# A change to a kernel

A Trainium2 kernel in raw Bass. Each change is traced through the code before it is run; then its result is given, and at the end why.

## The inputs

From the reference program:

~~~python
kernel_name = 'mk_gnn_preln_d2_gnn_r32_a3cde5'
~~~

The reference program's inputs, by name, type and shape:

~~~text
x: float32 [3125, 128]
src: int32 [100000]
dst: int32 [100000]
edge_weight: float32 [100000]
L0_gnn_ln1_g: float32 [128]
L0_gnn_ln1_b: float32 [128]
L0_gnn_W_head: float32 [128, 128]
L0_gnn_W_tail: float32 [128, 128]
L0_gnn_W_ent: float32 [128, 128]
L0_gnn_attn: float32 [1, 8, 16]
L0_gnn_ln2_g: float32 [128]
L0_gnn_ln2_b: float32 [128]
L0_gnn_W_ff1: float32 [512, 128]
L0_gnn_b_ff1: float32 [512]
L0_gnn_W_ff2: float32 [128, 512]
L0_gnn_b_ff2: float32 [128]
L1_gnn_W0: float32 [128, 128]
L1_gnn_b0: float32 [128]
L1_gnn_W1: float32 [128, 128]
L1_gnn_b1: float32 [128]
L1_gnn_W2: float32 [128, 128]
L1_gnn_b2: float32 [128]
~~~

## The kernel

This version passes the check below. Parts that the changes do not touch are left out, as marked.

~~~python
from contextlib import ExitStack
import concourse.bass as bass
from concourse import mybir
F32 = mybir.dt.float32
BF16 = mybir.dt.bfloat16
I32 = mybir.dt.int32
ALU = mybir.AluOpType
ACT = mybir.ActivationFunctionType
AX = mybir.AxisListType
P = 128
N_NODES = 3125
N_EDGES = 100000
F = 128
BN = 125
NB = N_NODES // BN
HEADS, HD = 8, 16
D_FF = 4 * F
FFC = D_FF // P
HOPS, ALPHA, SLOPE, EPS = 5, 0.15, 0.2, 1e-5
LAYERS = 3
TILES = -(-N_EDGES // P)
CHUNKS = 16
ITEM_COUNT = N_EDGES // P + NB
G = 4
SLOTS = 4
PER_ITER = G * SLOTS
ITEMS = -(-ITEM_COUNT // PER_ITER) * PER_ITER
ITERS = ITEMS // PER_ITER
GROUPS = ITERS * SLOTS
CI = ITEMS // CHUNKS
L = CI * P
GB = -(-GROUPS // P)
KB = -(-ITEMS // P)
BANK = 512
BPB = BANK // F
BANKS = -(-NB // BPB)
BIG = 1e30
PAD_ITEMS = ITEMS - ITEM_COUNT
FULL_ITERS = ITERS - PAD_ITEMS
assert PAD_ITEMS < CI and CI == ITERS
AHEAD = SLOTS - 1
TABLES = HOPS - 1
WN = 5
WINDOWS = N_NODES // WN
WPB = BN // WN
WIN_ITEM_COUNT = N_EDGES // P + WINDOWS
BG = 2
BUILD_HOPS = HOPS - 1
KW = -(-WIN_ITEM_COUNT // P)
WIN_ITEMS = KW * P
BUILD_ITERS = WIN_ITEMS // (BUILD_HOPS * SLOTS * BG)
CELL = NB * WN
assert CELL == BN
ROW = P
WIN_SPARE = SLOTS * BG
RING = 5
assert FULL_ITERS < BUILD_ITERS < ITERS
assert WINDOWS * WN == N_NODES and WPB * WN == BN and BUILD_ITERS * BUILD_HOPS * SLOTS * BG == WIN_ITEMS
NEXT_BANK = (5, 6, 5, 6, 7)
assert NB % RING == 0 and len(NEXT_BANK) == RING
KEY = 32
assert KEY > NB
ROUND = 1.5 * 2.0 ** 23
PROJ = [(q // 2 * BANKS + q % 2 * BPB, min(NB, q // 2 * BANKS + (BPB if q % 2 == 0 else BANKS))) for q in range(7)]
assert PROJ[0][0] == 0 and PROJ[-1][1] == NB and all(p[1] == q[0] for p, q in zip(PROJ, PROJ[1:])) and 2 * BPB - 1 == BANKS
SCANS = 4
EXP_PARTS = 3
RADIX_BITS = 6
RADIX = 1 << RADIX_BITS
SORT_PASSES = 2
assert N_NODES + BN < RADIX ** SORT_PASSES
W_SUMS = (NB + 1) * F
MASKS = 9
assert PER_ITER == CHUNKS and ITEMS % CHUNKS == 0 and CHUNKS * HEADS == P and NB * BN == N_NODES
assert W_SUMS + NB + 1 <= BANKS * BANK and BANKS < 8
def bank_buckets(k):
    return k * BPB, min(NB, (k + 1) * BPB)
PARTS = ((0, (BANKS + 1) // 2), ((BANKS + 1) // 2, BANKS))
def part_buckets(part):
    return part[0] * BPB, min(NB, part[1] * BPB)
def gnn_stack(nc, a, out):
    ctx = ExitStack()
    with ctx:
        def sb(name, shape, dt=F32):
            return ctx.enter_context(nc.sbuf_tensor(name, shape, dt))
        def sem(name):
            return ctx.enter_context(nc.semaphore(name))
        def dram(name, shape, dt=F32):
            return nc.dram_tensor(name, shape, dt, kind="Internal").ap()
        tab_he = dram("tab_he", (N_NODES, 2 * F))
        edge_fe = dram("edge_fe", (P, ITEMS, F))
        tab_f = dram("tab_f", (N_NODES, F))
        FIELDS = ("src", "dst", "edge_weight")
# ... lines 94 to 102 left out
        ps = ctx.enter_context(nc.psum_tensor("ps", [P, 8 * BANK], F32))
        def bank(k, n=BANK):
            return ps[:, k * BANK:k * BANK + n]
        small = bank(7)
# ... lines 107 to 117 left out
        iota_bn = iota_p[:, 0:BN]
# ... lines 119 to 137 left out
        target = sb("target", [1, WIN_ITEMS], I32)
# ... lines 139 to 156 left out
        U = sb("U", [P, 3 * L])
# ... lines 158 to 160 left out
        KEY_MAIN = L - P
# ... lines 162 to 164 left out
        def part(n):
            at[0] += n
            assert at[0] <= 3 * L
            return U[:, at[0] - n:at[0]]
# ... lines 169 to 194 left out
        def sort_part(*shape):
            n = shape[0] if len(shape) == 1 else shape[0] * shape[1]
            sort_at[0] += n
            assert sort_at[0] <= 2 * NB * F
            v = U[:, sort_at[0] - n:sort_at[0]]
            return v if len(shape) == 1 else v.rearrange("p (t c) -> p t c", c=shape[1])
# ... lines 201 to 210 left out
        s_lower = sort_part(P)
        win_all = U[:, 0:3 * WIN_ITEMS].rearrange("p (k n) -> p k n", k=KW)
        win_src, win_dst, win_wt = (win_all[:, :, n * P:(n + 1) * P] for n in range(3))
        win_bkt = U[:, 3 * WIN_ITEMS:4 * WIN_ITEMS].rearrange("p (k e) -> p k e", e=P)
        win_rows = [win_src, win_bkt, win_dst, win_wt]
        win_to = [win_src, win_bkt, win_dst, raw[:].rearrange("p (k e) -> p k e", e=P)]
        win_tmp = [U[:, 3 * WIN_ITEMS + k * WINDOWS:3 * WIN_ITEMS + (k + 1) * WINDOWS] for k in range(3)]
        assert 4 * WIN_ITEMS <= 2 * NB * F and 3 * WIN_ITEMS + 3 * WINDOWS <= 2 * NB * F and 3 * F + 2 * D_FF <= WIN_ITEMS
        cols_at = 2 * NB * F
        assert 4 * WIN_ITEMS <= (NB + 1) * F + NB * BN
        win_p, win_b, win_dd, win_same = (U[:, cols_at + k * WIN_ITEMS:cols_at + (k + 1) * WIN_ITEMS] for k in range(4))
        win_w = raw
        wrow = na.rearrange("p b f -> p (b f)")[:, 0:WIN_ITEMS]
        wtmp = na.rearrange("p b f -> p (b f)")[0:1, WIN_ITEMS:2 * WIN_ITEMS]
        gap_f = gap[:].bitcast(F32)
        gap_at = [0]
        def gap_part(s_, j, n):
            gap_at[0] += s_ * j * n
            return gap_f[:, gap_at[0] - s_ * j * n:gap_at[0]].rearrange("p (s j n) -> p s j n", s=s_, j=j)
        hot_p = gap_part(2, BG, P)
        prod = gap_part(2, BG, CELL)
        win_acc = gap_part(SLOTS, BG, ROW)
        spare0 = gap_part(1, 1, WIN_SPARE)[0:1, 0, 0, :]
        dinv_row = gap_f[:, 0:N_NODES]
        wide = WPB * ROW
        ex_flat = ex_it[:].rearrange("p i h -> p (i h)")
        ring = [ex_flat[:, 0:wide], ex_flat[:, wide:2 * wide], fe_a[:].rearrange("p b f -> p (b f)")[:, 0:wide],
                x_sb.rearrange("p b f -> p (b f)")[:, 0:wide], ga_flat[:, 0:wide]]
        def cells_of(u):
            return ring[u][0:BN].rearrange("p (w n) -> p w n", n=ROW)[:, :, 0:CELL].rearrange(
                "p w (b d) -> p w b d", b=NB)
        turned_q = hot_flat[:, 0:RING * BN].rearrange("p (u n) -> p u n", n=BN)
        win_counted = sem("win_counted")
        win_summed = sem("win_summed")
        win_known = sem("win_known")
        win_rows_in = sem("win_rows_in")
        win_rows_ready = sem("win_rows_ready")
        win_turned = sem("win_turned")
        win_cols = sem("win_cols")
        win_out = sem("win_out")
        wrow_in = sem("wrow_in")
        cols_in = sem("cols_in")
        targets_ready = sem("targets_ready")
        pool_link = sem("pool_link")
        prod_ready = sem("prod_ready")
        cell_sums = sem("cell_sums")
        acc_ready = sem("acc_ready")
        acc_out = [sem(f"acc_out{k}") for k in range(SLOTS)]
        hops_done = sem("hops_done")
        sum_link = sem("sum_link")
        dinv_ready = sem("dinv_ready")
        dinv_out = sem("dinv_out")
        dinv_in = sem("dinv_in")
        adj_in = [sem(f"adj_in{u}") for u in range(RING)]
        loops_in = sem("loops_in")
        conv_done = sem("conv_done")
        conv_scaled = sem("conv_scaled")
        conv_out = sem("conv_out")
        next_done = sem("next_done")
        next_out = sem("next_out")
# ... lines 271 to 357 left out
        def staged_before(s):
            return GROUPS + AHEAD + (s - 1) * GROUPS
        def got_at(s, r, k, r0):
            if k < SLOTS - 1:
                return r * (16 * G) + 16 * G * (ITERS * s + 1)
            skipped = PAD_ITEMS * s
            if r0 < FULL_ITERS:
                return r * (16 * G) + 16 * (G * (ITERS * s + 1) - skipped)
            return r * (16 * (G - 1)) + 16 * (G * ITERS * s - skipped + FULL_ITERS + G - 1)
        def cut(*at):
            return list(zip(at[:-1], at[1:]))
        def msgs_before(s):
            return GROUPS + 1 + 2 * s * GROUPS
        def item_of(r, k, ahead=0):
            return r * PER_ITER + (k + ahead) * G
        def win_item(s, r, k, j=0):
            return r * (SLOTS * BG) + ((s - 1) * BUILD_ITERS * SLOTS * BG + k * BG + j)
        def steps_before(s):
            return (s - 1) * BUILD_ITERS * SLOTS
        WIN_COUNT_AT, WIN_GATHER_AT, WIN_ROWS_AT, WIN_TURN_AT, WIN_OUT_AT = 8, 14, 22, 26, 31
        KEY_LOAD_AT, KEY_AT, KEY_AT2 = 33, 36, 39
        WHY_BOUNDED = "a count of the NB bounds at or below the item"
        WHY_WINDOWS = "a window or a spare row after them"
        def buckets_of(pe, i):
            _, b = nc.values_load_multi_w_load_instructions(bucket_row[0:1, bass.ds(i, G)], engines=(pe.engine,),
                                                            min_val=0, max_val=NB,
                                                            skip_runtime_bounds_check_because=WHY_BOUNDED)
            return b
        def proj_view(q, col):
            k, n = q % 2 * BPB, PROJ[q][1] - PROJ[q][0]
            return ps[0:BN, k * BANK:(k + n) * BANK].rearrange("p (k n) -> p k n", n=BANK)[:, :, col * F:(col + 1) * F]
        def turned_rows(v):
            return ps[:, (4, 6, 0)[v] * BANK:(4, 6, 0)[v] * BANK + KB * P]
        def nodes_of(table):
            return table.rearrange("(b p) f -> p b f", p=BN)
        LOADS = 3 + 3 + LAYERS + 6 + LAYERS
        block = ctx.enter_context(nc.Block())
        @block.sync
        def _(sp):
            in_rows = {n: a[n][0:TILES * P].rearrange("(p t) -> p t", p=P) for n in FIELDS}
            sp.dma_start(dst_all, in_rows["dst"]).then_inc(dst_in, 16)
            sp.dma_start(dst_next, a["dst"][1:TILES * P + 1].rearrange("(p t) -> p t", p=P)).then_inc(dst_in, 16)
            for k, n in enumerate(FIELDS):
                of = a[n] if n != "edge_weight" else a[n].bitcast(I32)
                sp.dma_start(srt[:, k, :], of[0:TILES * P].rearrange("(t e) -> t e", e=P)).then_inc(edges_copied, 16)
            sp.dma_start(h0[0:BN], nodes_of(a["x"])).then_inc(x_in, 16)
# ... lines 404 to 412 left out
            loads += [(b_gcn[:, k:k + 1], a[f"L1_gnn_b{k}"].rearrange("(p o) -> p o", o=1)) for k in range(LAYERS)]
            assert len(loads) == LOADS
            for to, of in loads:
                sp.dma_start(to, of, allow_slow_non_contiguous=True).then_inc(consts_in, 16)
# ... lines 417 to 446 left out
            sp.dma_start(nodes_of(tab_he[:, F:2 * F]), x_sb[0:BN]).then_inc(table_out, 16)
            for r0, r1 in cut(0, WIN_OUT_AT, KEY_LOAD_AT, FULL_ITERS, ITERS):
                if r0 == WIN_OUT_AT:
                    sp.wait_ge(win_known, 1)
# ... lines 451 to 453 left out
                    for n in range(3):
                        sp.dma_start(cols_d[:, n * WIN_ITEMS:(n + 1) * WIN_ITEMS].rearrange("p (k e) -> p k e", e=P),
                                     win_to[n]).then_inc(win_out, 16)
                if r0 == KEY_LOAD_AT:
                    sp.wait_ge(key_out, 16 * steps)
                    sp.wait_ge(win_out, 64)
                    for c in range(CHUNKS):
# ... lines 461 to 463 left out
                        sp.dma_start(key_last[c * HEADS:(c + 1) * HEADS, :],
                                     own[KEY_MAIN:L].partition_broadcast(HEADS)).then_inc(key_in, 16)
                with sp.Fori(r0, r1) as r:
                    for k in range(SLOTS):
                        sp.wait_ge(got[k], got_at(0, r, k, r0))
                        sp.dma_start(edge_fe[:, bass.ds(item_of(r, k), G), :],
                                     ga_wide[:, k, :, F:2 * F]).then_inc(stored[k], 16)
            sp.wait_ge(shares_ready, EXP_PARTS)
            for k in range(SLOTS):
                sp.wait_ge(stored[k], 16 * (ITERS + (k == SLOTS - 1)))
            with sp.Fori(0, ITERS) as r:
                for k in range(SLOTS):
                    sp.wait_ge(groups_done, r * SLOTS + (k + 1))
                    sp.dma_start(ga[:, k], edge_fe[:, bass.ds(item_of(r, k), G), :]).then_inc(loaded[k], 16)
            for k in range(SLOTS):
                sp.sem_inc(acc_out[k], 16 * BG)
            sp.wait_ge(targets_ready, 1)
            for n in range(HOPS):
                if n:
                    with sp.Fori(0, BUILD_ITERS) as r:
                        for k in range(SLOTS):
                            _, to = nc.values_load_multi_w_load_instructions(
                                target[0:1, bass.ds(win_item(n, r, k), BG)], engines=(sp.engine,), min_val=0,
                                max_val=WINDOWS + WIN_SPARE - 1, skip_runtime_bounds_check_because=WHY_WINDOWS)
                            sp.wait_ge(acc_ready, r * SLOTS + (steps_before(n) + k + 2))
                            for j in range(BG):
                                sp.dma_start(adj[:, bass.ds(to[j], 1), :].rearrange("p w c -> p (w c)"),
                                             win_acc[:, k, j, :]).then_inc(acc_out[k], 16)
                if n < HOPS - 1:
                    for k in range(BANKS):
                        b0, b1 = bank_buckets(k)
                        sp.wait_ge(sums_out, n * BANKS + k + 1)
                        sp.dma_start(nodes_of(tab_f)[:, b0:b1], na[0:BN, b0:b1]).then_inc(table_out, 16)
            for k in range(SLOTS):
                sp.wait_ge(acc_out[k], 16 * BG * (BUILD_HOPS * BUILD_ITERS + 1))
            sp.wait_ge(dinv_ready, 1)
            sp.dma_start(dinv_d.rearrange("(b p) -> p b", p=BN), dinv[0:BN],
                         allow_slow_non_contiguous=True).then_inc(dinv_out, 16)
            buckets_d = adj[:, 0:WINDOWS, :].rearrange("p (q w) c -> p q (w c)", q=NB)
            def load_bucket(u, q):
                sp.dma_start(ring[u], buckets_d[:, bass.ds(q, 1), :].rearrange("p q c -> p (q c)")
                             ).then_inc(adj_in[u], 16)
            sp.wait_ge(hops_done, 1)
            for u in range(RING):
                if u == 3:
                    sp.wait_ge(dinv_out, 16)
                    sp.dma_start(dinv_row, dinv_d.partition_broadcast(P)).then_inc(dinv_in, 16)
# ... lines 511 to 514 left out
            for n in range(LAYERS):
                last = n == LAYERS - 1
                if not last:
                    passes = [(0, NB // RING - 1, RING), (NB // RING - 1, NB // RING, RING - NB)]
                else:
                    passes = [(0, NB // RING - 1, RING)]
                for r0, r1, ahead in passes:
                    with sp.Fori(r0, r1) as r:
                        for u in range(RING):
                            sp.wait_ge(conv_done, r * RING + (n * NB + u + 1))
# ... lines 525 to 532 left out
        def _(pool):
# ... lines 534 to 569 left out
            for k in range(KB):
                pool.indirect_dma_start(row_all[:, k, :], None, tiles,
                                        bass.IndirectOffsetOnAxis(ap=item_t[:, k:k + 1], axis=0)).then_inc(rows_in, 16)
            def gather_pass(before, table, to, r0=0, r1=ITERS):
                with pool.Fori(r0, r1) as r:
                    for k in range(SLOTS):
                        pool.wait_ge(staged, r * SLOTS + (before + k + 1))
                        pool.sem_inc(begun, 1)
                        for j in range(G - (k == SLOTS - 1 and r0 >= FULL_ITERS)):
                            pool.indirect_dma_start(
                                to[:, k, j, :], None, table,
                                bass.IndirectOffsetOnAxis(ap=stage[:, k, j:j + 1], axis=0)).then_inc(got[k], 16)
# ... lines 582 to 589 left out
            links = [0]
            def chain(ins):
                links[0] += 1
                ins.then_inc(pool_link, 1)
                pool.wait_ge(pool_link, links[0])
            g = nc.gpsimd
# ... lines 596 to 610 left out
            chain(g.tensor_tensor(of_steps[1], of_steps[1], spares, ALU.add))
            g.tensor_copy(target[:], wtmp).then_inc(targets_ready, 1)
            for s in range(1, HOPS):
                pool.wait_ge(table_out, 16 * (2 + s * BANKS))
# ... lines 615 to 617 left out
        def _(act):
            def std(n, part=(0, BANKS)):
                c0, c1 = part_buckets(part)
                act.wait_ge(var_ready, n)
                nc.scalar.activation(stat[0:BN, 2, c0:c1], stat[0:BN, 1, c0:c1], ACT.Sqrt).then_inc(std_ready, 1)
            def turn_out(n, part):
                for k in range(*part):
                    b0, b1 = bank_buckets(k)
                    act.wait_ge(turned, n * BANKS + k + 1)
                    nc.scalar.copy(hT[:, b0 * BN:b1 * BN], bank(k, (b1 - b0) * BN)).then_inc(turned_out, 1)
            def stage_group(r, k, ahead=0):
                to = (k + ahead) % SLOTS
                nc.scalar.copy(stage[:, to, :], src_it[:, bass.ds(item_of(r, k, ahead), G)]).then_inc(staged, 1)
            def stage_pass(s):
                with act.Fori(0, ITERS) as r:
                    for k in range(SLOTS):
                        act.wait_ge(groups_done, r * SLOTS + (s * GROUPS + k + 1))
                        stage_group(r, k)
# ... lines 636 to 651 left out
            nc.scalar.copy(item_deg.rearrange("p k n g -> p k (n g)"), ps[:, 0:GB * BANK].rearrange(
                "p (k n) -> p k n", n=BANK)[:, :, 0:BN * G]).then_inc(item_degs_out, 1)
            act.wait_ge(logs_ready, 1)
            nc.scalar.activation(log_deg[0:BN], log_deg[0:BN], ACT.Ln).then_inc(logs_ready, 1)
            def score_groups(r0, r1):
                with act.Fori(r0, r1) as r:
                    for k in range(SLOTS):
                        act.wait_ge(hot_turned, r * SLOTS + (k + 1))
                        nc.scalar.copy(hot_t[:, k % 2], bank(k % 2)[0:BN].rearrange("p (g e) -> p g e", g=G)
                                       ).then_inc(hot_t_out, 1)
                        act.wait_ge(scores_done, r * SLOTS + (SLOTS + k))
                        act.wait_ge(stored[(k + AHEAD) % SLOTS], r * 16 + 16)
                        stage_group(r, k, AHEAD)
# ... lines 665 to 692 left out
            act.dma_start(wrow, win_d.partition_broadcast(P)).then_inc(wrow_in, 16)
            act.dma_start(U[:, cols_at:cols_at + 3 * WIN_ITEMS], cols_d).then_inc(cols_in, 16)
            for s in range(1, HOPS):
                stage_pass(s)
# ... lines 697 to 717 left out
            for n in range(LAYERS):
                with act.Fori(0, NB // RING) as r:
                    for u in range(RING):
                        act.wait_ge(conv_scaled, r * RING + (n * NB + u + 1))
                        nc.scalar.activation(turned_q[:, u, :], turned_q[:, u, :],
                                             ACT.Relu if n < LAYERS - 1 else ACT.Identity,
                                             bias=b_gcn[:, n:n + 1]).then_inc(conv_out, 1)
        @block.tensor
        def _(pe):
            def clear(banks):
                for k in banks:
                    nc.tensor.matmul(bank(k), zeros[:, 0:P], zeros[:], start=True, stop=False, skip_group_check=True)
            def sum_pass(s):
                for r0, r1 in ((0, BUILD_ITERS), (BUILD_ITERS, ITERS)) if s else ((0, ITERS),):
                    sum_groups(s, r0, r1, s > 0 and r0 == 0)
            def sum_groups(s, r0, r1, building):
                with pe.Fori(r0, r1) as r:
                    for k in range(SLOTS):
                        if building:
                            pe.wait_ge(prod_ready, r * SLOTS + (steps_before(s) + k + 1))
                            pe.wait_ge(acc_ready, r * SLOTS + (steps_before(s) + k + 1))
                            for j in range(BG):
                                mm = nc.tensor.matmul(ps[:, 7 * BANK + j * CELL:7 * BANK + (j + 1) * CELL],
                                                      hot_p[:, k % 2, j, :], prod[:, k % 2, j, :],
                                                      start=True, stop=True)
                            mm.then_inc(cell_sums, 1)
                        buckets = buckets_of(pe, item_of(r, k))
                        pe.wait_ge(msgs_ready, r * (2 * SLOTS) + (msgs_before(s) + 2 * (k + 1)))
                        for j, b in enumerate(buckets):
                            if s == 1:
                                nc.tensor.matmul(ps[0:BN, bass.ds(b + W_SUMS, 1)], hot[:, k, j, :],
                                                 w_it[:, bass.ds(r * PER_ITER + (k * G + j), 1)],
                                                 start=False, stop=False, skip_group_check=True)
                            mm = nc.tensor.matmul(ps[0:BN, bass.ds(b * F, F)], hot[:, k, j, :], ga[:, k, j, :],
                                                  start=False, stop=False, skip_group_check=True)
                        mm.then_inc(groups_done, 1)
            def turn(n, rows_, part):
                pe.wait_ge(h_ready, len(PARTS) * n + PARTS.index(part) + 1)
                for k in range(*part):
                    b0, b1 = bank_buckets(k)
                    for b in range(b0, b1):
                        t = nc.tensor.transpose(bank(k)[:, (b - b0) * BN:(b - b0 + 1) * BN], rows_[0:BN, b, :],
                                                ident[0:BN, 0:BN])
                    t.then_inc(turned, 1)
            pe.sem_inc(groups_done, SLOTS)
            pe.sem_inc(hots_used, SLOTS)
            pe.wait_ge(masks_set, MASKS)
            pe.wait_ge(zeros_set, 3)
            pe.wait_ge(counted, 1)
            nc.tensor.matmul(small[:, 0:NB + 1], ones[:], thr[:, 1, :], start=True, stop=True).then_inc(summed, 1)
            pe.wait_ge(order_known, 1)
            with pe.If(pe.value_load(disorder[0:1, 0:1], min_val=0, max_val=TILES * P) != 0):
                pe.wait_ge(sort_masks, 3)
                for n in range(SORT_PASSES):
# ... lines 772 to 799 left out
            for q, (b0, b1) in enumerate(PROJ):
# ... lines 801 to 803 left out
                for b in range(b0, b1):
                    mm = nc.tensor.matmul(bank(q % 2 * BPB + b - b0, 3 * F)[0:BN], hT[:, b * BN:(b + 1) * BN], w_qkv[:],
                                          start=True, stop=True)
                mm.then_inc(proj_done, 1)
            pe.wait_ge(proj_out, 2 * len(PROJ))
            pe.wait_ge(tails_out, 2 * len(PROJ))
# ... lines 810 to 821 left out
            for k in range(GB * G):
                mm = nc.tensor.matmul(small[0:BN, 0:NB], item_deg[:, k // G, :, k % G], grp_hot[:, k, :],
                                      start=(k == 0), stop=(k == GB * G - 1))
            mm.then_inc(degs_ready, 1)
            pe.wait_ge(scaled, 1)
            pe.wait_ge(bucket_in, 16)
            def score_groups(r0, r1):
                with pe.Fori(r0, r1) as r:
                    for k in range(SLOTS):
# ... lines 831 to 837 left out
                        for j, b in enumerate(buckets):
                            mm = nc.tensor.matmul(bank(2 + k % 2)[:, j * F:(j + 1) * F], hot_t[:, k % 2, j, :],
                                                  nb_pad[0:BN, bass.ds(b, 1), :].rearrange("p b f -> p (b f)"),
                                                  start=True, stop=True)
                        mm.then_inc(tails_ready, 1)
            score_groups(0, WIN_COUNT_AT)
            pe.wait_ge(win_counted, 1)
# ... lines 845 to 891 left out
            for part_ in PARTS:
# ... lines 893 to 896 left out
                for q in range(*part_):
# ... lines 898 to 907 left out
                    for b in range(b0, b1):
                        for c in range(FFC):
                            mm = nc.tensor.matmul(bank(4 + q % 2)[0:BN, (b - b0) * F:(b - b0 + 1) * F],
                                                  ffa[:, c, (b - b0) * BN:(b - b0 + 1) * BN], ff2_t[:, c, :],
                                                  start=(c == 0), stop=(c == FFC - 1))
                    mm.then_inc(ff2_done, 1)
            for part_ in PARTS:
                turn(2, na, part_)
            for k in range(BANKS):
                pe.wait_ge(turned_out, 2 * BANKS + k + 1)
                b0, b1 = bank_buckets(k)
                for b in range(b0, b1):
                    mm = nc.tensor.matmul(bank(k)[0:BN, (b - b0) * F:(b - b0 + 1) * F],
                                          hT[:, b * BN:(b + 1) * BN], w_gcn[:, 0, :], start=True, stop=True)
                mm.then_inc(gcn_done, 1)
            pe.wait_ge(table_ready, 1 + BANKS)
            def next_product(n, r, u):
                pe.wait_ge(conv_out, r * RING + (n * NB + u + 1))
                if n or u >= 2:
                    pe.wait_ge(next_out, r * RING + (n * NB + u - 1))
                nc.tensor.matmul(bank(NEXT_BANK[u], F)[0:BN], turned_q[:, u, :],
                                 w_gcn[:, n + 1, :] if n < LAYERS - 1 else ident[:],
                                 start=True, stop=True).then_inc(next_done, 1)
            for n in range(LAYERS):
# ... lines 932 to 934 left out
                with pe.Fori(0, NB // RING) as r:
                    for u in range(RING):
                        pe.wait_ge(loops_in, r * RING + (n * NB + u + 1))
                        cells = cells_of(u)
                        for b in range(NB):
                            mm = nc.tensor.matmul(bank(u, BN).rearrange("p (w d) -> p w d", d=WN), rows_[0:BN, b, :],
                                                  cells[:, :, b, :], start=(b == 0), stop=(b == NB - 1))
                        mm.then_inc(conv_done, 1)
                        if u:
                            next_product(n, r, u - 1)
                    next_product(n, r, RING - 1)
        @block.vector
        def _(dve):
            count = [0]
            def link(ins):
                count[0] += 1
                ins.then_inc(dve_link, 1)
                dve.wait_ge(dve_link, count[0])
            v = nc.vector
            def tt(to, x, y, op):
                link(v.tensor_tensor(to, x, y, op))
# ... lines 956 to 965 left out
                dve.wait_ge(std_ready, n)
                link(v.reciprocal(inv, dev))
                tt(to, to, over_f(inv), ALU.mult)
            def over_f(x):
                return x.unsqueeze(2).to_broadcast([BN, x.shape[1], F])
            def over_nodes(k, n=NB):
                return rowvec[0:BN, k:k + 1, :].to_broadcast([BN, n, F])
            def onehots(to, r, k, ahead=0):
                return v.tensor_tensor(to[:, (k + ahead) % SLOTS],
                                       dloc[:, bass.ds(item_of(r, k, ahead), G)].unsqueeze(2).to_broadcast([P, G, BN]),
                                       iota_bn.unsqueeze(1).to_broadcast([P, G, BN]), ALU.is_equal)
            def message_pass(s):
                for r0, r1 in cut(0, FULL_ITERS, BUILD_ITERS, ITERS) if s else cut(0, ITERS):
                    message_groups(s, r0, r1, s > 0 and r0 < BUILD_ITERS)
                dve.wait_ge(groups_done, SLOTS + (s + 1) * GROUPS)
            def build_factors(s, r, k):
                i = win_item(s, r, k)
                v.tensor_tensor(hot_p[:, k % 2], win_p[:, bass.ds(i, BG)].unsqueeze(2).to_broadcast([P, BG, P]),
                                iota_p[:].unsqueeze(1).to_broadcast([P, BG, P]), ALU.is_equal)
                for j in range(BG):
                    i = win_item(s, r, k, j)
                    ins = v.tensor_scalar(prod[:, k % 2, j, :], iota_bn, win_b[:, bass.ds(i, 1)], win_w[:, bass.ds(i, 1)],
                                          ALU.is_equal, ALU.mult)
                ins.then_inc(prod_ready, 1)
            def build_sums(s, r, k):
                dve.wait_ge(cell_sums, r * SLOTS + (steps_before(s) + k + 1))
                dve.wait_ge(acc_out[k], r * (16 * BG) + 16 * BG * ((s - 1) * BUILD_ITERS + 1))
                for j in range(BG):
                    before = win_acc[:, k, j - 1, 0:CELL] if j else win_acc[:, (k - 1) % SLOTS, BG - 1, 0:CELL]
                    ins = v.scalar_tensor_tensor(
                        out=win_acc[:, k, j, 0:CELL], in0=before,
                        scalar=win_same[:, bass.ds(win_item(s, r, k, j), 1)],
                        in1=ps[:, 7 * BANK + j * CELL:7 * BANK + (j + 1) * CELL], op0=ALU.mult, op1=ALU.add)
                    if j < BG - 1:
                        ins.then_inc(sum_link, 1)
                        dve.wait_ge(sum_link, r * (SLOTS * (BG - 1)) + ((steps_before(s) + k) * (BG - 1) + j + 1))
                ins.then_inc(acc_ready, 1)
                dve.wait_ge(acc_ready, r * SLOTS + (steps_before(s) + k + 2))
            def message_groups(s, r0, r1, building):
                with dve.Fori(r0, r1) as r:
                    for k in range(SLOTS):
                        if building:
                            build_factors(s, r, k)
                        if s == 0:
                            dve.wait_ge(loaded[k], r * 16 + 16)
                        else:
                            dve.wait_ge(got[k], got_at(s, r, k, r0))
                        onehots(hot, r, k).then_inc(msgs_ready, 1)
                        i = item_of(r, k)
                        rows_ = ga[:, k].rearrange("p g (h d) -> p (g h) d", h=HEADS)
                        by = ex_it[:, bass.ds(i, G), :].rearrange("p g h -> p (g h)").unsqueeze(2).to_broadcast(
                            [P, G * HEADS, HD])
                        v.tensor_tensor(rows_, rows_, by, ALU.mult).then_inc(msgs_ready, 1)
                        if building:
                            build_sums(s, r, k)
            def sort_edges():
                sort_count = [0]
                def chain(ins):
                    sort_count[0] += 1
                    ins.then_inc(sort_link, 1)
                    dve.wait_ge(sort_link, sort_count[0])
                dve.wait_ge(sort_in, 32)
                chain(v.memset(edges, 0.0))
                chain(v.tensor_copy(edges[:, :, 0], s_raw.bitcast(I32)))
                chain(v.tensor_copy(edges[:, :, 1], dst_allf))
                chain(v.tensor_copy(edges[:, :, 2], s_digit))
                dve.wait_ge(sort_masks, 3)
                for n in range(SORT_PASSES):
# ... lines 1034 to 1036 left out
                    chain(v.tensor_scalar(s_raw.bitcast(I32), s_raw.bitcast(I32), *(
                        (RADIX - 1, None, ALU.bitwise_and) if n == 0 else (RADIX_BITS, None, ALU.arith_shift_right))))
                    chain(v.tensor_copy(s_digit, s_raw.bitcast(I32)))
                    for d in range(RADIX):
                        chain(v.tensor_scalar(s_raw, s_digit, float(d), 0.0, ALU.is_lt, ALU.add,
                                              accum_out=s_count[:, d:d + 1]))
                    dve.sem_inc(sort_counted, 1)
                    dve.wait_ge(sort_summed, n + 1)
                    chain(v.tensor_copy(s_base, bank(0, RADIX)))
                    steps, before = [0], sort_count[0]
                    STEPS = 8 + 4 * (n == 0)
                    with dve.Fori(0, TILES) as r:
                        def step(ins):
                            steps[0] += 1
                            ins.then_inc(sort_link, 1)
                            dve.wait_ge(sort_link, r * STEPS + (before + steps[0]))
                        v.tensor_tensor(s_hot, s_iota, s_digit[:, bass.ds(r, 1)].to_broadcast([P, RADIX]),
                                        ALU.is_equal).then_inc(sort_hot, 1)
# ... lines 1055 to 1176 left out
            onehots(hot, 0, 0).then_inc(msgs_ready, 1)
            def score_groups(r0, r1):
                with dve.Fori(r0, r1) as r:
                    for k in range(SLOTS):
# ... lines 1181 to 1251 left out
            for k in range(SLOTS):
                dve.wait_ge(stored[k], 16 * (ITERS + (k == SLOTS - 1)))
            dve.sem_inc(key_free, 1)
            dve.wait_ge(score_out, -(-CI // BPB))
            def scan_carried(n, to, gaps, data, last, back, summing=False):
# ... lines 1257 to 1276 left out
                if summing:
                    link(v.tensor_scalar(cut, cut, -1.0, 1.0, ALU.mult, ALU.add))
                    v.tensor_tensor(to_col, cut, run, ALU.mult).then_inc(carry_ready, 1)
                else:
                    v.scalar_tensor_tensor(out=to_col, in0=cut, scalar=-BIG, in1=run, op0=ALU.mult,
                                           op1=ALU.add).then_inc(carry_ready, 1)
                dve.wait_ge(carry_turned, n + 1)
# ... lines 1284 to 1294 left out
            scan_carried(2, fw, bw, ex_flat, fw[:, L - 1:L], False, summing=True)
            scan_carried(3, bw[:, ::-1], gap[:, 1:L + 1][:, ::-1], fw[:, ::-1], bw[:, 0:1], True)
            dve.sem_inc(sums_known, 1)
            for n, part_ in enumerate(parts):
                dve.wait_ge(sum_logs_ready, n + 1)
                v.tensor_tensor(e_sc[:, part_], e_sc[:, part_], bw[:, part_], ALU.subtract).then_inc(shifted, 1)
            for n in range(-(-CI // BPB)):
                j0, j1 = n * BPB, min(CI, (n + 1) * BPB)
                dve.wait_ge(exp_turned, n + 1)
                v.tensor_copy(ex_it[:, j0 * CHUNKS:j1 * CHUNKS, :].rearrange("p i h -> p (i h)"),
                              bank(n % BANKS, (j1 - j0) * P)).then_inc(exp_out, 1)
            dve.wait_ge(exp_out, -(-CI // BPB))
            dve.sem_inc(acc_ready, 1)
            for n in range(HOPS):
                message_pass(n)
                if n == 0:
                    dve.wait_ge(targets_ready, 1)
                    dve.wait_ge(cols_in, 16)
                    link(v.scalar_tensor_tensor(out=win_w[:], in0=win_dd, scalar=0.0, in1=win_w[:], op0=ALU.is_ge,
                                                op1=ALU.mult))
                    link(v.scalar_tensor_tensor(out=win_w[:], in0=win_dd, scalar=float(WN - 1), in1=win_w[:],
                                                op0=ALU.is_le, op1=ALU.mult))
                    link(v.scalar_tensor_tensor(out=win_b, in0=win_b, scalar=float(WN), in1=win_dd, op0=ALU.mult,
                                                op1=ALU.add))
                if n == 1:
                    link(v.tensor_scalar(stat[0:BN, 0, :], ps[0:BN, W_SUMS:W_SUMS + NB], 1.0, None, ALU.add))
                for k in range(BANKS):
                    b0, b1 = bank_buckets(k)
# ... lines 1323 to 1328 left out
                if n == HOPS - 2:
                    dve.wait_ge(std_ready, 4)
                    link(v.reciprocal(dinv[0:BN], dinv[0:BN]))
                    v.tensor_tensor(dinv[0:BN], dinv[0:BN], w_deg[0:BN], ALU.mult).then_inc(dinv_ready, 1)
            dve.sem_inc(hops_done, 1)
            tt(na[0:BN], na[0:BN], h0[0:BN], ALU.add)
            dve.wait_ge(x_again, 16)
# ... lines 1336 to 1362 left out
            def add_loops(n, r, u):
                dve.wait_ge(adj_in[u % RING], r * 16 + 16 * (n * (NB // RING) + u // RING + 1))
                own = cells_of(u % RING)[:, :, bass.ds(r * RING + u, 1), :].rearrange("p w b d -> p w (b d)")
                v.tensor_tensor(own, own, ident[0:BN, 0:BN].rearrange("p (w d) -> p w d", d=WN),
                                ALU.add).then_inc(loops_in, 1)
            def scale_bucket(n, r, u):
                dve.wait_ge(conv_done, r * RING + (n * NB + u + 1))
                v.tensor_tensor(turned_q[:, u, :], bank(u, BN), dinv_row[:, bass.ds(r * (RING * BN) + u * BN, BN)],
                                ALU.mult).then_inc(conv_scaled, 1)
            def next_rows(n, r, u):
                dve.wait_ge(next_done, r * RING + (n * NB + u + 1))
                to = (na, nb_)[n % 2][0:BN, bass.ds(r * RING + u, 1), :].rearrange("p b f -> p (b f)")
                if n < LAYERS - 1:
                    ins = v.tensor_scalar(to, bank(NEXT_BANK[u], F)[0:BN], dinv[0:BN, bass.ds(r * RING + u, 1)], None,
                                          ALU.mult)
                else:
                    ins = v.tensor_tensor(to, bank(NEXT_BANK[u], F)[0:BN],
                                          h0[0:BN, bass.ds(r * RING + u, 1), :].rearrange("p b f -> p (b f)"), ALU.add)
                ins.then_inc(next_out, 1)
            for n in range(LAYERS):
                add_loops(n, 0, 0)
# ... lines 1384 to 1392 left out
_EDGE = {"src": 0, "dst": N_NODES + BN, "edge_weight": 0}
def kernel(**inputs):
# ... lines 1395 to 1399 left out
    for name, value in inputs.items():
# ... lines 1401 to 1404 left out
        args[name] = nc.dram_tensor("in_" + name, x.shape, mybir.dt.from_np(x.dtype), kind="ExternalInput").ap()
    out = nc.dram_tensor("out_0", (N_NODES, F), F32, kind="ExternalOutput").ap()
# ... lines 1407 to 1410 left out
~~~

## The check

Each version is built for the chip and then run in the instruction-level simulator with its race detector on. The run must end, and the outputs must be finite and agree with the reference within bounds. A version can fail by a data race, a semaphore race, a deadlock, NaN or inf, wrong values, a read of memory that it has not written, or a refusal by the build. The simulator fills memory that was never written with NaN and refuses most reads of bytes that still belong to an earlier tile.

## Change 1, to the kernel above

~~~diff
--- before.py
+++ after.py
@@ -44,18 +44,19 @@
 WINDOWS = N_NODES // WN
 WPB = BN // WN
 WIN_ITEM_COUNT = N_EDGES // P + WINDOWS
-BG = 2
+BG = 4
+BSLOTS = SLOTS // 2
 BUILD_HOPS = HOPS - 1
 KW = -(-WIN_ITEM_COUNT // P)
 WIN_ITEMS = KW * P
-BUILD_ITERS = WIN_ITEMS // (BUILD_HOPS * SLOTS * BG)
+BUILD_ITERS = WIN_ITEMS // (BUILD_HOPS * BSLOTS * BG)
 CELL = NB * WN
 assert CELL == BN
 ROW = P
-WIN_SPARE = SLOTS * BG
+WIN_SPARE = BSLOTS * BG
 RING = 5
-assert FULL_ITERS < BUILD_ITERS < ITERS
-assert WINDOWS * WN == N_NODES and WPB * WN == BN and BUILD_ITERS * BUILD_HOPS * SLOTS * BG == WIN_ITEMS
+assert 1 < FULL_ITERS < BUILD_ITERS < ITERS and SLOTS == 2 * BSLOTS and BG * NB * WN <= BANK
+assert WINDOWS * WN == N_NODES and WPB * WN == BN and BUILD_ITERS * BUILD_HOPS * BSLOTS * BG == WIN_ITEMS
 NEXT_BANK = (5, 6, 5, 6, 7)
 assert NB % RING == 0 and len(NEXT_BANK) == RING
 KEY = 32
@@ -229,7 +230,7 @@
             return gap_f[:, gap_at[0] - s_ * j * n:gap_at[0]].rearrange("p (s j n) -> p s j n", s=s_, j=j)
         hot_p = gap_part(2, BG, P)
         prod = gap_part(2, BG, CELL)
-        win_acc = gap_part(SLOTS, BG, ROW)
+        win_acc = gap_part(BSLOTS, BG, ROW)
         spare0 = gap_part(1, 1, WIN_SPARE)[0:1, 0, 0, :]
         dinv_row = gap_f[:, 0:N_NODES]
         wide = WPB * ROW
@@ -255,7 +256,7 @@
         prod_ready = sem("prod_ready")
         cell_sums = sem("cell_sums")
         acc_ready = sem("acc_ready")
-        acc_out = [sem(f"acc_out{k}") for k in range(SLOTS)]
+        acc_out = [sem(f"acc_out{u}") for u in range(BSLOTS)]
         hops_done = sem("hops_done")
         sum_link = sem("sum_link")
         dinv_ready = sem("dinv_ready")
@@ -370,10 +371,10 @@
             return GROUPS + 1 + 2 * s * GROUPS
         def item_of(r, k, ahead=0):
             return r * PER_ITER + (k + ahead) * G
-        def win_item(s, r, k, j=0):
-            return r * (SLOTS * BG) + ((s - 1) * BUILD_ITERS * SLOTS * BG + k * BG + j)
+        def win_item(s, r, u, j=0):
+            return r * (BSLOTS * BG) + ((s - 1) * BUILD_ITERS * BSLOTS * BG + u * BG + j)
         def steps_before(s):
-            return (s - 1) * BUILD_ITERS * SLOTS
+            return (s - 1) * BUILD_ITERS * BSLOTS
         WIN_COUNT_AT, WIN_GATHER_AT, WIN_ROWS_AT, WIN_TURN_AT, WIN_OUT_AT = 8, 14, 22, 26, 31
         KEY_LOAD_AT, KEY_AT, KEY_AT2 = 33, 36, 39
         WHY_BOUNDED = "a count of the NB bounds at or below the item"
@@ -475,27 +476,27 @@
                 for k in range(SLOTS):
                     sp.wait_ge(groups_done, r * SLOTS + (k + 1))
                     sp.dma_start(ga[:, k], edge_fe[:, bass.ds(item_of(r, k), G), :]).then_inc(loaded[k], 16)
-            for k in range(SLOTS):
-                sp.sem_inc(acc_out[k], 16 * BG)
+            for u in range(BSLOTS):
+                sp.sem_inc(acc_out[u], 16 * BG)
             sp.wait_ge(targets_ready, 1)
             for n in range(HOPS):
                 if n:
                     with sp.Fori(0, BUILD_ITERS) as r:
-                        for k in range(SLOTS):
+                        for u in range(BSLOTS):
                             _, to = nc.values_load_multi_w_load_instructions(
-                                target[0:1, bass.ds(win_item(n, r, k), BG)], engines=(sp.engine,), min_val=0,
+                                target[0:1, bass.ds(win_item(n, r, u), BG)], engines=(sp.engine,), min_val=0,
                                 max_val=WINDOWS + WIN_SPARE - 1, skip_runtime_bounds_check_because=WHY_WINDOWS)
-                            sp.wait_ge(acc_ready, r * SLOTS + (steps_before(n) + k + 2))
+                            sp.wait_ge(acc_ready, r * BSLOTS + (steps_before(n) + u + 2))
                             for j in range(BG):
                                 sp.dma_start(adj[:, bass.ds(to[j], 1), :].rearrange("p w c -> p (w c)"),
-                                             win_acc[:, k, j, :]).then_inc(acc_out[k], 16)
+                                             win_acc[:, u, j, :]).then_inc(acc_out[u], 16)
                 if n < HOPS - 1:
                     for k in range(BANKS):
                         b0, b1 = bank_buckets(k)
                         sp.wait_ge(sums_out, n * BANKS + k + 1)
                         sp.dma_start(nodes_of(tab_f)[:, b0:b1], na[0:BN, b0:b1]).then_inc(table_out, 16)
-            for k in range(SLOTS):
-                sp.wait_ge(acc_out[k], 16 * BG * (BUILD_HOPS * BUILD_ITERS + 1))
+            for u in range(BSLOTS):
+                sp.wait_ge(acc_out[u], 16 * BG * (BUILD_HOPS * BUILD_ITERS + 1))
             sp.wait_ge(dinv_ready, 1)
             sp.dma_start(dinv_d.rearrange("(b p) -> p b", p=BN), dinv[0:BN],
                          allow_slow_non_contiguous=True).then_inc(dinv_out, 16)
@@ -733,13 +734,13 @@
             def sum_groups(s, r0, r1, building):
                 with pe.Fori(r0, r1) as r:
                     for k in range(SLOTS):
-                        if building:
-                            pe.wait_ge(prod_ready, r * SLOTS + (steps_before(s) + k + 1))
-                            pe.wait_ge(acc_ready, r * SLOTS + (steps_before(s) + k + 1))
+                        if building and k % 2 == 0:
+                            u = k // 2
+                            pe.wait_ge(prod_ready, r * BSLOTS + (steps_before(s) + u + 1))
+                            pe.wait_ge(acc_ready, r * BSLOTS + (steps_before(s) + u + 1))
                             for j in range(BG):
                                 mm = nc.tensor.matmul(ps[:, 7 * BANK + j * CELL:7 * BANK + (j + 1) * CELL],
-                                                      hot_p[:, k % 2, j, :], prod[:, k % 2, j, :],
-                                                      start=True, stop=True)
+                                                      hot_p[:, u, j, :], prod[:, u, j, :], start=True, stop=True)
                             mm.then_inc(cell_sums, 1)
                         buckets = buckets_of(pe, item_of(r, k))
                         pe.wait_ge(msgs_ready, r * (2 * SLOTS) + (msgs_before(s) + 2 * (k + 1)))
@@ -975,37 +976,41 @@
                                        dloc[:, bass.ds(item_of(r, k, ahead), G)].unsqueeze(2).to_broadcast([P, G, BN]),
                                        iota_bn.unsqueeze(1).to_broadcast([P, G, BN]), ALU.is_equal)
             def message_pass(s):
-                for r0, r1 in cut(0, FULL_ITERS, BUILD_ITERS, ITERS) if s else cut(0, ITERS):
+                for r0, r1 in cut(0, 1, FULL_ITERS, BUILD_ITERS, ITERS) if s else cut(0, ITERS):
+                    if s and r0 == BUILD_ITERS:
+                        build_sums(s, BUILD_ITERS - 1, BSLOTS - 1)
                     message_groups(s, r0, r1, s > 0 and r0 < BUILD_ITERS)
                 dve.wait_ge(groups_done, SLOTS + (s + 1) * GROUPS)
-            def build_factors(s, r, k):
-                i = win_item(s, r, k)
-                v.tensor_tensor(hot_p[:, k % 2], win_p[:, bass.ds(i, BG)].unsqueeze(2).to_broadcast([P, BG, P]),
+            def build_factors(s, r, u):
+                i = win_item(s, r, u)
+                v.tensor_tensor(hot_p[:, u], win_p[:, bass.ds(i, BG)].unsqueeze(2).to_broadcast([P, BG, P]),
                                 iota_p[:].unsqueeze(1).to_broadcast([P, BG, P]), ALU.is_equal)
                 for j in range(BG):
-                    i = win_item(s, r, k, j)
-                    ins = v.tensor_scalar(prod[:, k % 2, j, :], iota_bn, win_b[:, bass.ds(i, 1)], win_w[:, bass.ds(i, 1)],
+                    i = win_item(s, r, u, j)
+                    ins = v.tensor_scalar(prod[:, u, j, :], iota_bn, win_b[:, bass.ds(i, 1)], win_w[:, bass.ds(i, 1)],
                                           ALU.is_equal, ALU.mult)
                 ins.then_inc(prod_ready, 1)
-            def build_sums(s, r, k):
-                dve.wait_ge(cell_sums, r * SLOTS + (steps_before(s) + k + 1))
-                dve.wait_ge(acc_out[k], r * (16 * BG) + 16 * BG * ((s - 1) * BUILD_ITERS + 1))
+            def build_sums(s, r, u):
+                dve.wait_ge(cell_sums, r * BSLOTS + (steps_before(s) + u + 1))
+                dve.wait_ge(acc_out[u], r * (16 * BG) + 16 * BG * ((s - 1) * BUILD_ITERS + 1))
                 for j in range(BG):
-                    before = win_acc[:, k, j - 1, 0:CELL] if j else win_acc[:, (k - 1) % SLOTS, BG - 1, 0:CELL]
+                    before = win_acc[:, u, j - 1, 0:CELL] if j else win_acc[:, (u - 1) % BSLOTS, BG - 1, 0:CELL]
                     ins = v.scalar_tensor_tensor(
-                        out=win_acc[:, k, j, 0:CELL], in0=before,
-                        scalar=win_same[:, bass.ds(win_item(s, r, k, j), 1)],
+                        out=win_acc[:, u, j, 0:CELL], in0=before,
+                        scalar=win_same[:, bass.ds(win_item(s, r, u, j), 1)],
                         in1=ps[:, 7 * BANK + j * CELL:7 * BANK + (j + 1) * CELL], op0=ALU.mult, op1=ALU.add)
                     if j < BG - 1:
                         ins.then_inc(sum_link, 1)
-                        dve.wait_ge(sum_link, r * (SLOTS * (BG - 1)) + ((steps_before(s) + k) * (BG - 1) + j + 1))
+                        dve.wait_ge(sum_link, r * (BSLOTS * (BG - 1)) + ((steps_before(s) + u) * (BG - 1) + j + 1))
                 ins.then_inc(acc_ready, 1)
-                dve.wait_ge(acc_ready, r * SLOTS + (steps_before(s) + k + 2))
+                dve.wait_ge(acc_ready, r * BSLOTS + (steps_before(s) + u + 2))
             def message_groups(s, r0, r1, building):
                 with dve.Fori(r0, r1) as r:
                     for k in range(SLOTS):
-                        if building:
-                            build_factors(s, r, k)
+                        if building and k % 2 == 0:
+                            build_factors(s, r, k // 2)
+                            if k or r0:
+                                build_sums(s, r if k else r - 1, (k // 2 - 1) % BSLOTS)
                         if s == 0:
                             dve.wait_ge(loaded[k], r * 16 + 16)
                         else:
@@ -1016,8 +1021,6 @@
                         by = ex_it[:, bass.ds(i, G), :].rearrange("p g h -> p (g h)").unsqueeze(2).to_broadcast(
                             [P, G * HEADS, HD])
                         v.tensor_tensor(rows_, rows_, by, ALU.mult).then_inc(msgs_ready, 1)
-                        if building:
-                            build_sums(s, r, k)
             def sort_edges():
                 sort_count = [0]
                 def chain(ins):
~~~

### Trace

1. The hunks in order.
 - Constants: `BG` 2→4, new `BSLOTS` = 2, `BUILD_ITERS` and `WIN_SPARE` by BSLOTS, new asserts.
 - `win_acc` has BSLOTS slots; `acc_out` has 2 semaphores.
 - `win_item`, `steps_before` count by BSLOTS.
 - SP: priming of `acc_out`, target loads of BG=4, four stores per step, final waits.
 - PE: window matmuls only at even k, u = k//2, four cells in bank 7.
 - DVE: factors at even k, sums of the previous step after the factors, a peeled range `cut(0, 1, ...)`, and a trailing `build_sums` before the fourth range.

2. Constants. N_EDGES//P = 781, NB = 25, ITEM_COUNT = 806, PER_ITER = 16, ITERS = 51, ITEMS = 816, PAD_ITEMS = 10, FULL_ITERS = 41. WINDOWS = 625, WIN_ITEM_COUNT = 1406, KW = 11, WIN_ITEMS = 1408. BUILD_ITERS = 1408/(4·2·4) = 44, as before (4·4·2). The asserts hold: 1<41<44<51, 4·25·5 = 500 ≤ 512, 44·4·8 = 1408. WIN_SPARE is 8 both times, so adj and spare sizes agree.

3. Space in `gap_f`. Old: hot_p 2·2·128 = 512, prod 2·2·125 = 500, win_acc 4·2·128 = 1024, spare 8, total 2044 words. New: 1024 + 1000 + 1024 + 8 = 3056 words. `gap` holds at least columns 1:L+1, with CI = 51 and L = 6528, and `dinv_row` needs 3125. 3056 fits below 3125. Could something else live in gap words 2044..3056 during the hops? `gap` feeds the scan as keys up to scan 3, before the hops. `spare0` moves from word 2036 to 3048; it is used by name on Pool. Its writer is in left-out lines, but the name is unchanged. Does Pool or DVE set `win_acc` columns 125..127? `ROW` is 128, and only 0:CELL is printed as written; stores copy all 128. Some hidden initialisation of `win_acc` may exist; win_acc moves from words 1012..2036 to 2024..3048. Its total is 1024 words either way, and a fill by the name follows it. If the hidden fill is `win_acc[...]` with rank-four slices, it fits both. If nothing fills it, gap's old scan contents occupy those words, all within 1..L. Both locations lie within L, so the bytes were written.

4. PSUM bank 7. Old cells used columns 0..250, new 0..500 of bank 7. Message accumulation: `b * F` with b up to NB=25, so column 25·128+127 = 3327; W_SUMS = 26·128 = 3328 through 3353, inside bank 6 (3072..3583). Bank 7 starts at 3584. No overlap. Each matmul has `start=True`, and on one bank each clears the written bits, which is harmless as each group is a single matmul: the data stays. The width 125 is one bank: 3584+3·125..3584+500. Legal.

5. DVE schedule for s=1. Ranges: (0,1), (1,41), (41,44), (44,51). In range (0,1), r=0: k=0: factors(u=0), `if k or r0` false. k=2: factors(u=1), sums(r, (1-1)%2 = 0). Range (1,41), r=1, k=0: factors(u=0), sums(r-1, (0-1)%2 = 1); k=2: factors(1), sums(r,0). Range (41,44) likewise, r0=41 true, r-1=40 in its first trip. Then at r0 == 44, `build_sums(s, 43, 1)` precedes the plain groups. Every step 0..87 gets one factors and one sums, in order.

6. Does the factors write overwrite hot_p[:, u] while PE reads? Factors for step t write slot t%2. Step t-2 used it. Just before, DVE executed sums(t-2) (after factors(t-1)), which waited `cell_sums` ≥ t-1, i.e. PE's matmuls of step t-2 finished. Step 2: factors at r=1,k=0; sums(0) ran at r=0,k=2. It is ordered. For s=2 step 88: factors(88) at r=0; sums(87) and sums(86) both done earlier in pass 1. Ordered.

7. PE against the bank-7 readers. PE step t waits `acc_ready` ≥ t+1. acc_ready is 1 from the `sem_inc`, plus one per sums; t+1 means sums(t-1) is complete. For t=0: 1. Good. For t=1: sums(0) done. DVE runs sums(0) after factors(1), before hots of k=2. So no bank conflict with reads of bank 7 by sums.

8. Deadlock question. PE order: step0, group k0, group k1, step1, group k2, group k3, step2. DVE: factors0, msg0, msg1, factors1, sums0, msg2, msg3, factors2, sums1. sums0 needs cell_sums 1: PE step0 needs prod_ready 1, done. PE step1 needs prod 2 and acc_ready 2: both precede msg2 on DVE. PE group k2 needs msg2, which comes after. sums1 needs step1's matmuls, needing only acc 2. The cycle does not form. msg on DVE waits `got[k]`, produced by Pool after ACT's staging after `groups_done` of r*SLOTS + s*GROUPS + k+1; those groups are PE groups already issued. The PE at group g is also blocked by step (g even) needing sums of the prior step. For PE group 4 (r=1,k0): step2 needs factors2 and sums1. DVE reaches those after msg3. got[0] at r=1 follows group done 4+s·GROUPS+1 minus SLOTS preset; that is group 0 of this pass. Fine.

9. Trailing edge. PE ranges: (0,44) building, (44,51). Step 87 at r=43,k=2 follows factors87. DVE then msg k2,k3, and sums(43,1): int r gives cell_sums 43·2+0+1+1 = 88. acc_out[1]: 43·16·4+64·(0+1) = 2816. Arithmetic on ints, `bass.ds(int,1)`: win_item = 43·8+4+j, for j=3 351. Good; s=2 adds 352.

10. `acc_out`: store semaphores. Primed to 64. sums(r,u) waits 64·(r+1+(s-1)·44): all r prior stores of the slot complete, four stores of 16 each. r=0: 64, primed. For r-1 in k=0 the expression is `(r-1)*64 + ...`; with r≥1. Is `r - 1` supported? A loop value is already used with `r * 4 + const`; `(r-1)*8+const` is a linear form, and subtraction of an integer amounts to an added constant. In a slice `bass.ds(win_item(...))` the minimum is r=1 → 0·8+4; no negative index. A WAR on the previous accumulator: slot (u-1) is read by sums and by the DMA at once; reads only. The read slot's rewrite waits its stores.

11. SP wait: `acc_ready` ≥ r·2+steps+u+2: sums of step t complete gives t+2. Right. SP between hops: hop n's stores occur before waiting `sums_out` of n. In pass n all 88 sums finish within `message_pass`, before sums_out. Then n=4 ends at 64·(4·44+1) = 11328 per semaphore: 64+4·44·64 = 11328. It meets.
 Could sums wait acc_out while SP is stuck? In hop n, SP enters its build loop only after `sums_out` of n-1 and table stores; DVE hop n waits got, later anyway.

12. Semaphore races. `sum_link`: per step BG-1 = 3 increments. r·6+((steps+u)·3+j+1): step t=2r+u gives 3t+j+1. Exact. `acc_ready` DVE waits t+2. `dve.wait_ge(targets_ready)` unchanged. `prod_ready` is incremented by the last `tensor_scalar` only, and PE's wait covers the earlier factor ops on the same in-order DVE, as for the old form.

13. RAW across steps: sums(t) j=0 reads slot u-1's j=3, whose completion was waited by acc_ready. Step 0 reads slot 1's j=3: `win_acc[:, 1, 3]`, times win_same[0]. The old one read slot 3, j=1, the last row too: words 2036-128..2036; now 3048-128. If its initial value is gap data from the scan, finite; with win_same 0 the product is 0. Is it NaN-bearing? Gap scan operands are finite flags; all 6528 columns written for the scan. `win_same` may be gathered from `cols_in`, the DVE waits it at n==0. Fine.

14. Indices on target: `values_load_multi` of 4 registers rather than 2, under a two-slot loop, so 8 loads per iteration on SP as before. PE loads G=4 through the same call already, so four registers are possible. The hidden Pool lines build `spares` with WIN_SPARE; a duplicate target within flight: spares distinguish 8 positions modulo 8. With an unfinished window the item goes to its own spare row. Slot u's eight items per iteration map to distinct spares if the spare index is item mod 8; reuse after 8 items is guarded by the acc_out wait of the same slot. That period equals BSLOTS·BG = 8.

15. DVE operands: 3-D broadcast [128,4,128] has the rank of the old one. Matmul reads float32 as before. The dinv_row store at the end overwrites gap words 0..3125 in `dinv_in`, after `hops_done`; the acc_out waits precede it on SP and PE's last window read precedes hops_done.

16. Weighing: the riskiest access is the factor rewrite of hot_p/prod before sums of the previous step; it closes on `dve.wait_ge(cell_sums, ...)` of sums(t-2). Order, counts and the gap capacity hold. Residual risk sits in left-out lines touching gap. The forecast is a pass.

Verdict before the run: it passes the check (chance of passing: 84 in 100).

### Result

The version passed the check. It also gave the right result on a Trainium2 chip.

## Why change 1 passed

A near version failed with a data race:

~~~text
PsumBankConflict: PSUM bank conflict (core 0): DVE READ(ps) and the earlier PE WRITE(ps) both use PSUM bank 7, partitions 0-31, and nothing orders them: the earlier instruction is PE instruction #2939 and engine DVE is only synchronized with PE instructions through #2929.
Prior Instruction I-4242 :  PE Matmult out=[dt.float32@ps_set+3959:[[4096, 128], [1, 125]]] in=[dt.float32@gap_set+887:[[3265, 128], [1, 125]], dt.float32@gap_set+384:[[3265, 128], [1, 128]]] start_tensor_calc=True stop_tensor_calc=True tile_size=(128, 128) tile_position=(0, 0)  update:S[cell_sums]++1
[cut]
~~~

From that version to this one (the hunks that bear on the fault; 5 others are left out):

~~~diff
--- before.py
+++ after.py
@@ -45,18 +45,17 @@
 WPB = BN // WN
 WIN_ITEM_COUNT = N_EDGES // P + WINDOWS
-BG = 2
+BG = 4
+BSLOTS = SLOTS // 2
 BUILD_HOPS = HOPS - 1
 KW = -(-WIN_ITEM_COUNT // P)
 WIN_ITEMS = KW * P
-BUILD_ITERS = WIN_ITEMS // (BUILD_HOPS * SLOTS * BG)
+BUILD_ITERS = WIN_ITEMS // (BUILD_HOPS * BSLOTS * BG)
 CELL = NB * WN
 assert CELL == BN
 ROW = P
-WIN_SPARE = SLOTS * BG
+WIN_SPARE = BSLOTS * BG
 RING = 5
-assert FULL_ITERS < BUILD_ITERS < ITERS and FULL_ITERS > 1
-assert SLOTS % 2 == 0 and 2 * BG * NB * WN <= BANK
-LAG = 2
-assert WINDOWS * WN == N_NODES and WPB * WN == BN and BUILD_ITERS * BUILD_HOPS * SLOTS * BG == WIN_ITEMS
+assert 1 < FULL_ITERS < BUILD_ITERS < ITERS and SLOTS == 2 * BSLOTS and BG * NB * WN <= BANK
+assert WINDOWS * WN == N_NODES and WPB * WN == BN and BUILD_ITERS * BUILD_HOPS * BSLOTS * BG == WIN_ITEMS
 NEXT_BANK = (5, 6, 5, 6, 7)
 assert NB % RING == 0 and len(NEXT_BANK) == RING
@@ -386,7 +385,4 @@
                                                             skip_runtime_bounds_check_because=WHY_BOUNDED)
             return b
-        def cell_at(k, j):
-            at_ = 7 * BANK + (k % 2 * BG + j) * CELL
-            return ps[:, at_:at_ + CELL]
         def proj_view(q, col):
             k, n = q % 2 * BPB, PROJ[q][1] - PROJ[q][0]
@@ -739,11 +735,11 @@
                 with pe.Fori(r0, r1) as r:
                     for k in range(SLOTS):
-                        if building:
-                            pe.wait_ge(prod_ready, r * SLOTS + (steps_before(s) + k + 1))
-                            pe.wait_ge(acc_ready, r * SLOTS + (steps_before(s) + k + 1))
+                        if building and k % 2 == 0:
+                            u = k // 2
+                            pe.wait_ge(prod_ready, r * BSLOTS + (steps_before(s) + u + 1))
+                            pe.wait_ge(acc_ready, r * BSLOTS + (steps_before(s) + u + 1))
                             for j in range(BG):
-                                mm = nc.tensor.matmul(cell_at(k, j),
-                                                      hot_p[:, k % 2, j, :], prod[:, k % 2, j, :],
-                                                      start=True, stop=True)
+                                mm = nc.tensor.matmul(ps[:, 7 * BANK + j * CELL:7 * BANK + (j + 1) * CELL],
+                                                      hot_p[:, u, j, :], prod[:, u, j, :], start=True, stop=True)
                             mm.then_inc(cell_sums, 1)
                         buckets = buckets_of(pe, item_of(r, k))
@@ -983,35 +979,37 @@
                 for r0, r1 in cut(0, 1, FULL_ITERS, BUILD_ITERS, ITERS) if s else cut(0, ITERS):
                     if s and r0 == BUILD_ITERS:
-                        build_sums(s, BUILD_ITERS - 1, SLOTS - 1)
+                        build_sums(s, BUILD_ITERS - 1, BSLOTS - 1)
                     message_groups(s, r0, r1, s > 0 and r0 < BUILD_ITERS)
                 dve.wait_ge(groups_done, SLOTS + (s + 1) * GROUPS)
-            def build_factors(s, r, k):
-                i = win_item(s, r, k)
-                v.tensor_tensor(hot_p[:, k % 2], win_p[:, bass.ds(i, BG)].unsqueeze(2).to_broadcast([P, BG, P]),
+            def build_factors(s, r, u):
+                i = win_item(s, r, u)
+                v.tensor_tensor(hot_p[:, u], win_p[:, bass.ds(i, BG)].unsqueeze(2).to_broadcast([P, BG, P]),
                                 iota_p[:].unsqueeze(1).to_broadcast([P, BG, P]), ALU.is_equal)
                 for j in range(BG):
-                    i = win_item(s, r, k, j)
-                    ins = v.tensor_scalar(prod[:, k % 2, j, :], iota_bn, win_b[:, bass.ds(i, 1)], win_w[:, bass.ds(i, 1)],
+                    i = win_item(s, r, u, j)
+                    ins = v.tensor_scalar(prod[:, u, j, :], iota_bn, win_b[:, bass.ds(i, 1)], win_w[:, bass.ds(i, 1)],
                                           ALU.is_equal, ALU.mult)
                 ins.then_inc(prod_ready, 1)
-            def build_sums(s, r, k):
-                dve.wait_ge(cell_sums, r * SLOTS + (steps_before(s) + k + 1))
-                dve.wait_ge(acc_out[k], r * (16 * BG) + 16 * BG * ((s - 1) * BUILD_ITERS + 1))
+            def build_sums(s, r, u):
+                dve.wait_ge(cell_sums, r * BSLOTS + (steps_before(s) + u + 1))
+                dve.wait_ge(acc_out[u], r * (16 * BG) + 16 * BG * ((s - 1) * BUILD_ITERS + 1))
                 for j in range(BG):
-                    before = win_acc[:, k, j - 1, 0:CELL] if j else win_acc[:, (k - 1) % SLOTS, BG - 1, 0:CELL]
+                    before = win_acc[:, u, j - 1, 0:CELL] if j else win_acc[:, (u - 1) % BSLOTS, BG - 1, 0:CELL]
                     ins = v.scalar_tensor_tensor(
-                        out=win_acc[:, k, j, 0:CELL], in0=before,
-                        scalar=win_same[:, bass.ds(win_item(s, r, k, j), 1)],
-                        in1=cell_at(k, j), op0=ALU.mult, op1=ALU.add)
+                        out=win_acc[:, u, j, 0:CELL], in0=before,
+                        scalar=win_same[:, bass.ds(win_item(s, r, u, j), 1)],
+                        in1=ps[:, 7 * BANK + j * CELL:7 * BANK + (j + 1) * CELL], op0=ALU.mult, op1=ALU.add)
                     if j < BG - 1:
                         ins.then_inc(sum_link, 1)
-                        dve.wait_ge(sum_link, r * (SLOTS * (BG - 1)) + ((steps_before(s) + k) * (BG - 1) + j + 1))
+                        dve.wait_ge(sum_link, r * (BSLOTS * (BG - 1)) + ((steps_before(s) + u) * (BG - 1) + j + 1))
                 ins.then_inc(acc_ready, 1)
-                dve.wait_ge(acc_ready, r * SLOTS + (steps_before(s) + k + 1 + LAG))
+                dve.wait_ge(acc_ready, r * BSLOTS + (steps_before(s) + u + 2))
             def message_groups(s, r0, r1, building):
                 with dve.Fori(r0, r1) as r:
                     for k in range(SLOTS):
-                        if building:
-                            build_factors(s, r, k)
+                        if building and k % 2 == 0:
+                            build_factors(s, r, k // 2)
+                            if k or r0:
+                                build_sums(s, r if k else r - 1, (k // 2 - 1) % BSLOTS)
                         if s == 0:
                             dve.wait_ge(loaded[k], r * 16 + 16)
@@ -1024,6 +1022,4 @@
                             [P, G * HEADS, HD])
                         v.tensor_tensor(rows_, rows_, by, ALU.mult).then_inc(msgs_ready, 1)
-                        if building and (k or r0):
-                            build_sums(s, r if k else r - 1, (k - 1) % SLOTS)
             def sort_edges():
                 sort_count = [0]
@@ -1312,5 +1308,5 @@
                               bank(n % BANKS, (j1 - j0) * P)).then_inc(exp_out, 1)
             dve.wait_ge(exp_out, -(-CI // BPB))
-            dve.sem_inc(acc_ready, LAG)
+            dve.sem_inc(acc_ready, 1)
             for n in range(HOPS):
                 message_pass(n)
~~~

The easiest place to break is PSUM bank 7. `BG` cells of 125 columns sit there, and PE fills them for step t while DVE may still read those of step t-1. `pe.wait_ge(acc_ready, r * BSLOTS + (steps_before(s) + u + 1))` keeps the two apart. With the initial `dve.sem_inc(acc_ready, 1)`, the value t+1 is reached only once the sums of step t-1 are complete. In the other direction, DVE waits on `cell_sums` for t+1 before it reads.

The near version put alternate steps in separate columns of the same bank through `cell_at`, and started with `dve.sem_inc(acc_ready, LAG)`, `LAG = 2`. PE's wait for t+1 then proved only the sums of step t-2. PE could write step t during DVE's reads of step t-1.

The message names a PE write at 3959. That is 3584 + 375, or `cell_at` with odd k and j = 1, and nothing orders it with a DVE read of bank 7. The reading instruction is not printed; it is likely the sums of the neighbouring even step. The Trainium skill's PSUM page states the rule: two engines collide per bank and 32-partition quadrant, even at disjoint columns. The new version moves the sums behind the next factors but keeps a lag of one, so that the sums never overlap a bank 7 write.

The trace in hindsight. The forecast was right. Step 7 decided it, with steps 5, 6 and 12 on order and counts; step 16 ranked the factor rewrite as the riskiest access instead of bank 7. Step 13 is false in "`win_same` may be gathered from `cols_in`": that transfer fills `3 * WIN_ITEMS` columns, namely `win_p`, `win_b` and `win_dd`, while `win_same` is the fourth slice, and its writer is not printed. Step 14 is false in "Slot u's eight items per iteration": each slot has 4, two slots together 8. Steps 3 and 13 guessed at earlier contents of `gap`, and step 14 at the spare-row numbering. The pass settles for this run that `r - 1` builds, that the larger layout fits, and that no NaN came through.

To carry over. When a PE and DVE pipeline is deepened, subtract the semaphore's initial value from PE's wait to see which step's reads it proves finished. Separate columns do not allow a lag of two while both steps share a PSUM bank and partitions.
